# A change to a kernel

A Trainium2 kernel in Tile for eight cores. Each change is traced through the code before it is run; then its result is given, and at the end why.

## The reference

~~~python
import numpy as np
import jax
import jax.numpy as jnp
def _softmax(x, axis=-1):
    return jax.nn.softmax(x, axis=axis)
def _gelu(x):
    return jax.nn.gelu(x, approximate=True)
def _silu(x):
    return jax.nn.silu(x)
def _sigmoid(x):
    return jax.nn.sigmoid(x)
def _layernorm(x, axis=-1, eps=1e-05):
    m = jnp.mean(x, axis=axis, keepdims=True)
    v = jnp.var(x, axis=axis, keepdims=True)
    return (x - m) / jnp.sqrt(v + eps)
def _scatter_add(tgt, idx, src, axis=0):
    return tgt.at[idx].add(src)
def _segment_sum(src, seg, n):
    return jax.ops.segment_sum(src, seg, n)
kernel_name = 'mk_prb_d1_jaxref_r4_5a2ba7'
def setup_float32(seed: int=0):
    np.random.seed(seed)
    _w = jnp.asarray
    def _L0_attn_setup():
        import jax, jax.numpy as jnp
        import numpy as np
        DIM = 512
        N_HEADS = 16
        KV_RANK = 128
        NOPE = 128
        ROPE = 64
        VDIM = 128
        QK_HEAD = NOPE + ROPE
        THETA = 10000.0
        EPS = 1e-06
        SCALE = QK_HEAD ** (-0.5)
        NEG_INF = -1e+30
        def precompute_freqs(seq_len, head_dim, theta=THETA):
            freqs = 1.0 / theta ** (np.arange(0, head_dim, 2, dtype=np.float32) / head_dim)
            ang = np.outer(np.arange(seq_len, dtype=np.float32), freqs)
            return (jnp.asarray(np.cos(ang)), jnp.asarray(np.sin(ang)))
        def apply_rope(x, cos, sin):
            x2 = x.reshape(*x.shape[:-1], -1, 2)
            x0, x1 = (x2[..., 0], x2[..., 1])
            c = cos[None, :, None, :]
            s = sin[None, :, None, :]
            r0 = x0 * c - x1 * s
            r1 = x0 * s + x1 * c
            return jnp.stack([r0, r1], axis=-1).reshape(x.shape)
        def rmsnorm(x, w, eps=EPS):
            rms = jnp.sqrt(jnp.mean(x * x, axis=-1, keepdims=True) + eps)
            return x / rms * w
        key = jax.random.key(0)
        ks = jax.random.split(key, 5)
        B, S = (2, 512)
        sc = lambda n: 1.0 / np.sqrt(n)
        return {'x': jax.random.normal(ks[0], (B, S, DIM), jnp.float32), 'wq': jax.random.normal(ks[1], (N_HEADS * QK_HEAD, DIM), jnp.float32) * sc(DIM), 'wkv_a': jax.random.normal(ks[2], (KV_RANK + ROPE, DIM), jnp.float32) * sc(DIM), 'wkv_b': jax.random.normal(ks[3], (N_HEADS * (NOPE + VDIM), KV_RANK), jnp.float32) * sc(KV_RANK), 'wo': jax.random.normal(ks[4], (DIM, N_HEADS * VDIM), jnp.float32) * sc(N_HEADS * VDIM), 'kv_norm_w': jnp.ones((KV_RANK,), jnp.float32)}
    _L0_attn_in = _L0_attn_setup()
    def _L0_ffn_setup():
        import jax, jax.numpy as jnp
        import numpy as np
        B, S, D_IN, D_OUT = (4, 512, 512, 512)
        EPS = 1e-10
        key = jax.random.key(0)
        kx, kw, kb = jax.random.split(key, 3)
        x = jax.random.normal(kx, (B, S, D_IN), dtype=jnp.float32)
        weight = jax.random.normal(kw, (D_OUT, D_IN), dtype=jnp.float32) * 0.02
        bias = jax.random.normal(kb, (D_OUT,), dtype=jnp.float32) * 0.02
        return {'x': x, 'weight': weight, 'bias': bias}
    _L0_ffn_in = _L0_ffn_setup()
    _d = {'L0_attn_x': _L0_attn_in['x'], 'L0_attn_wq': _L0_attn_in['wq'], 'L0_attn_wkv_a': _L0_attn_in['wkv_a'], 'L0_attn_wkv_b': _L0_attn_in['wkv_b'], 'L0_attn_wo': _L0_attn_in['wo'], 'L0_attn_kv_norm_w': _L0_attn_in['kv_norm_w'], 'L0_ffn_weight': _L0_ffn_in['weight'], 'L0_ffn_bias': _L0_ffn_in['bias']}
    _x0 = _d['L0_attn_x']
    _d['L0_attn_x'] = jax.random.normal(jax.random.fold_in(jax.random.key(0), 1), (1, 2048, 512), dtype=_x0.dtype)
    del _x0
    return _d
def reference_float32(L0_attn_x, L0_attn_wq, L0_attn_wkv_a, L0_attn_wkv_b, L0_attn_wo, L0_attn_kv_norm_w, L0_ffn_weight, L0_ffn_bias):
    def _L0_attn_ref(x, wq, wkv_a, wkv_b, wo, kv_norm_w):
        import jax, jax.numpy as jnp
        import numpy as np
        DIM = 512
        N_HEADS = 16
        KV_RANK = 128
        NOPE = 128
        ROPE = 64
        VDIM = 128
        QK_HEAD = NOPE + ROPE
        THETA = 10000.0
        EPS = 1e-06
        SCALE = QK_HEAD ** (-0.5)
        NEG_INF = -1e+30
        def precompute_freqs(seq_len, head_dim, theta=THETA):
            freqs = 1.0 / theta ** (np.arange(0, head_dim, 2, dtype=np.float32) / head_dim)
            ang = np.outer(np.arange(seq_len, dtype=np.float32), freqs)
            return (jnp.asarray(np.cos(ang)), jnp.asarray(np.sin(ang)))
        def apply_rope(x, cos, sin):
            x2 = x.reshape(*x.shape[:-1], -1, 2)
            x0, x1 = (x2[..., 0], x2[..., 1])
            c = cos[None, :, None, :]
            s = sin[None, :, None, :]
            r0 = x0 * c - x1 * s
            r1 = x0 * s + x1 * c
            return jnp.stack([r0, r1], axis=-1).reshape(x.shape)
        def rmsnorm(x, w, eps=EPS):
            rms = jnp.sqrt(jnp.mean(x * x, axis=-1, keepdims=True) + eps)
            return x / rms * w
        B, S, _ = x.shape
        cos, sin = precompute_freqs(S, ROPE)
        q = (x @ wq.T).reshape(B, S, N_HEADS, QK_HEAD)
        q_nope, q_pe = (q[..., :NOPE], q[..., NOPE:])
        q_pe = apply_rope(q_pe, cos, sin)
        kv = x @ wkv_a.T
        kv_lat, k_pe = (kv[..., :KV_RANK], kv[..., KV_RANK:])
        k_pe = apply_rope(k_pe[:, :, None, :], cos, sin)[:, :, 0, :]
        wkv_b_h = wkv_b.reshape(N_HEADS, NOPE + VDIM, KV_RANK)
        q_lat = jnp.einsum('bshd,hdc->bshc', q_nope, wkv_b_h[:, :NOPE])
        kv_cache = rmsnorm(kv_lat, kv_norm_w)
        scores = (jnp.einsum('bshc,btc->bsht', q_lat, kv_cache) + jnp.einsum('bshr,btr->bsht', q_pe, k_pe)) * SCALE
        causal = jnp.tril(jnp.ones((S, S), bool))
        scores = jnp.where(causal[None, :, None, :], scores, NEG_INF)
        attn = jax.nn.softmax(scores, axis=-1)
        out_lat = jnp.einsum('bsht,btc->bshc', attn, kv_cache)
        out = jnp.einsum('bshc,hdc->bshd', out_lat, wkv_b_h[:, NOPE:])
        return out.reshape(B, S, N_HEADS * VDIM) @ wo.T
    def _L0_ffn_ref(x, weight, bias):
        import jax, jax.numpy as jnp
        import numpy as np
        B, S, D_IN, D_OUT = (4, 512, 512, 512)
        EPS = 1e-10
        scale = jnp.mean(jnp.abs(weight))
        w_t = jnp.clip(jnp.round(weight / (scale + EPS)), -1.0, 1.0)
        w_ste = weight + jax.lax.stop_gradient(w_t * scale - weight)
        return jnp.einsum('bsi,oi->bso', x, w_ste) + bias
    x = L0_attn_x
    xn = _layernorm(x, axis=-1)
    x = x + _L0_attn_ref(xn, L0_attn_wq, L0_attn_wkv_a, L0_attn_wkv_b, L0_attn_wo, L0_attn_kv_norm_w) + _L0_ffn_ref(xn, L0_ffn_weight, L0_ffn_bias)
    return x
_drawn_inputs = setup_float32
def setup_float32(seed=0):
    import zlib
    import numpy as np
    out = dict(_drawn_inputs(seed))
    spreads = {'L0_attn_kv_norm_w': (1.0, 0.2)}
    factors = {'L0_ffn_bias': 3.017}
    for name, (base, spread) in spreads.items():
        noise = np.random.default_rng([zlib.crc32(name.encode()), seed]).standard_normal(out[name].shape)
        drawn = base * np.exp(spread * noise) if base else spread * noise
        out[name] = jnp.asarray(drawn.astype(out[name].dtype))
    for name, factor in factors.items():
        out[name] = (out[name] * factor).astype(out[name].dtype)
    return out
def setup_inputs():
    return {k: jnp.asarray(v).astype(jnp.bfloat16) for k, v in setup_float32(0).items()}
def reference(**inputs):
    out = reference_float32(**{k: v.astype(jnp.float32) for k, v in inputs.items()})
    return jax.tree.map(lambda v: v.astype(jnp.bfloat16), out)
~~~

## The kernel

This version passes the check below. Lines that stand in the diff are not repeated here, as marked.

~~~python
import numpy as np
import concourse.bass as bass
from concourse import mybir
BF = mybir.dt.bfloat16
F32 = mybir.dt.float32
ALU = mybir.AluOpType
ACTF = mybir.ActivationFunctionType
AX = mybir.AxisListType
ET = mybir.EngineType
S, D, H = 2048, 512, 16
NOPE, ROPE, KV = 128, 64, 128
QKH = NOPE + ROPE
SCALE = float(QKH ** -0.5)
GROUPS = [list(range(8))]
def input_shard_spec():
    ax = ("core_a", "core_b", "hbm")
    return {"L0_attn_wo": (None, ax), "L0_attn_wq": (ax, None), "L0_attn_wkv_b": (ax, None)}
def _tables():
    bf = mybir.dt.np(BF)
    freqs = 1.0 / 10000.0 ** (np.arange(0, ROPE, 2, dtype=np.float32) / ROPE)
    ang = np.outer(np.arange(S, dtype=np.float32), freqs).astype(np.float32)
    cos, sin = np.cos(ang), np.sin(ang)
    c2 = np.repeat(cos, 2, axis=1)
    s2 = np.repeat(sin, 2, axis=1)
    s2[:, 0::2] *= -1.0
    cr = c2.reshape(256, 8, 64)
    sr = s2.reshape(256, 8, 64)
    qt = np.zeros((8, 128, 2, 256), np.float32)
    kt = np.zeros((8, 128, 2, 2, 64), np.float32)
    for r in range(8):
        for u in range(2):
            qt[r, 64 * u:64 * u + 64, 0] = cr[:, r].T
            qt[r, 64 * u:64 * u + 64, 1] = sr[:, r].T
        kt[r, :, 0] = cr[:, r].reshape(2, 128, 64).transpose(1, 0, 2)
        kt[r, :, 1] = sr[:, r].reshape(2, 128, 64).transpose(1, 0, 2)
    mask = np.zeros((8, 128, 16), np.float32)
    for r in range(8):
        for rr in range(8):
            for i in range(16):
                for ii in range(16):
                    mask[r, rr * 16 + i, ii] = 1.0 if (8 * i + rr) <= (8 * ii + r) else 0.0
    ident = np.eye(128, dtype=np.float32)
    perm = np.zeros((128, 128), np.float32)
    for p in range(128):
        perm[p, p ^ 1] = 1.0
    cst = np.concatenate([ident, perm], axis=1)
    pos = (8 * np.arange(128).reshape(8, 1, 16) + np.arange(8).reshape(1, 8, 1)).reshape(1024).astype(np.float32)
    own = (8 * np.arange(128).reshape(1, 128, 1) + np.arange(8).reshape(8, 1, 1)).astype(np.float32)
    return qt.astype(bf), kt, mask.astype(bf), cst.astype(bf), pos, own
def kernel(tc, ins, outs):
    with tc.manual_schedule():
        _kernel(tc, ins, outs)
def _kernel(tc, ins, outs):
    nc = tc.nc
    x, wq = ins["L0_attn_x"], ins["L0_attn_wq"]
    wkva, wkvb, wo = ins["L0_attn_wkv_a"], ins["L0_attn_wkv_b"], ins["L0_attn_wo"]
    kvw, fw, fb = ins["L0_attn_kv_norm_w"], ins["L0_ffn_weight"], ins["L0_ffn_bias"]
    out = outs[0]
    qt_np, kt_np, mask_np, cst_np, pos_np, own_np = _tables()
    qt_d = nc.inline_tensor(qt_np, name="qtab")
    kt_d = nc.inline_tensor(kt_np, name="ktab")
    mask_d = nc.inline_tensor(mask_np, name="masktab")
    cst_d = nc.inline_tensor(cst_np, name="csttab")
    pos_d = nc.inline_tensor(pos_np, name="postab")
    own_d = nc.inline_tensor(own_np, name="owntab")
    with tc.sbuf_pool(name="sb", bufs=1) as sb, tc.psum_pool(name="ps", bufs=1) as pp:
        def T(shape, dt, name, bufs=1):
            return sb.tile(shape, dt, name=name, tag=name, bufs=bufs)
        def PS(tag, shape, dt=F32):
            return pp.tile(shape, dt, name="ps_" + tag, tag=tag, bufs=2 if tag == "sc" else 1)
        cst = T([128, 256], BF, "cst")
        ident, perm = cst[:, 0:128], cst[:, 128:256]
        wbo = T([128, 2, 2, 128], BF, "wbo")
        wqn = T([128, 2, 512], BF, "wqn")
        wqp = T([128, 512], BF, "wqp")
        wa = T([128, 2, 512], BF, "wa")
        x_sb = T([128, 2, 512], BF, "x_sb")
        kt = T([128, 2, 2, 64], F32, "kt")
        qt = T([128, 2, 256], BF, "qt")
        mask = T([128, 16], BF, "mask")
        kvw_b = T([128, 128], BF, "kvw_b")
        wo_sb = T([128, 4, 256], BF, "wo_sb")
        fw_sb = T([128, 4, 512], BF, "fw_sb")
        fb_b = T([128, 512], BF, "fb_b")
        wqv = wq[:, :].rearrange("(h e) i -> e h i", e=QKH)
        nc.scalar.dma_start(out=wbo[:], in_=wkvb[:, :].rearrange("(h two d) k -> d h two k", h=2, two=2))
        nc.scalar.dma_start(out=wqn[:], in_=wqv[0:128])
        nc.scalar.dma_start(out=cst[:], in_=cst_d[:, :])
        pid = nc.sync.partition_id()
        xv = x[0].rearrange("(b p r) d -> r p b d", b=2, r=8)
        nc.sync.dma_start(out=x_sb[:], in_=xv[bass.ds(pid, 1)][0])
        nc.gpsimd.dma_start(out=wqp[0:64], in_=wqv[128:192, 0])
        nc.gpsimd.dma_start(out=wqp[64:128], in_=wqv[128:192, 1])
        nc.gpsimd.dma_start(out=wa[:, 0], in_=wkva[0:128, :])
# ... lines 95 to 105 stand in the diff
        nc.vector.memset(ones[:], 1.0)
        nc.vector.memset(onesf[:], 1.0)
        nc.vector.memset(mhalf[:], -0.5)
        wp = [T([128, 8, 512], BF, "wp%d" % u) for u in range(2)]
        wqpT = T([128, 8, 512], BF, "wqpT")
        kall = T([128, 8, 512], BF, "kall")
        wov = T([128, 8, 1024], BF, "wov")
        ccm = tc.collective(replica_groups=GROUPS, shared_outs=[wp[0][:], wp[1][:], wqpT[:], kall[:], wov[:]], sems=5)
        cc = ccm.__enter__()
        def bcast(k, dst, src):
# ... lines 116 to 127 stand in the diff
            nc.tensor.transpose(pt[:, 128 * k:128 * k + 128], wqp[:, 128 * k:128 * k + 128], ident)
        nc.scalar.copy(wqpm[:], pt[:])
        w_wp0 = bcast(0, wp[0], wpm[0])
        w_wp1 = bcast(1, wp[1], wpm[1])
        w_pe = bcast(2, wqpT, wqpm)
        waT = T([128, 4, 192], BF, "waT")
        pt = PS("y", [128, 4, 256], BF)
        for k in range(4):
            nc.tensor.transpose(pt[:, k, 0:128], wa[:, 0, 128 * k:128 * k + 128], ident)
            nc.tensor.transpose(pt[:, k, 128:192], wa[0:64, 1, 128 * k:128 * k + 128], ident[0:64, 0:64])
        nc.scalar.copy(waT[:], pt[:, :, 0:192])
        st = T([128, 2, 6], F32, "st")
        mv = T([128, 2, 2], F32, "mv")
        rstd = T([128, 2], F32, "rstd")
        xn = T([128, 2, 512], BF, "xn")
        xnT = T([128, 4, 256], BF, "xnT")
        for b in range(2):
            nc.vector.bn_stats(out=st[:, b], in_=x_sb[:, b])
        for b in range(2):
            nc.vector.bn_aggr(out=mv[:, b], in_=st[:, b])
        nc.vector.tensor_single_scalar(rstd[:], mv[:, :, 1], 1e-5, ALU.add)
# ... lines 149 to 160 stand in the diff
                nc.tensor.transpose(pt[:, k], xn[:, b, 128 * k:128 * k + 128], ident)
            if b == 0:
                nc.vector.tensor_copy(xnT[:, :, 0:128], pt[:])
            else:
                nc.scalar.copy(xnT[:, :, 128:256], pt[:])
        kvp = PS("av", [128, 2, 512])
        for b in range(2):
            for k in range(4):
                nc.tensor.matmul(kvp[:, b, 0:192], xnT[:, k, 128 * b:128 * b + 128], waT[:, k], start=k == 0, stop=k == 3)
        ss = T([128, 2], F32, "ss")
        junk = T([128, 2048], F32, "junk")
        rr = T([128, 2], F32, "rr")
        kvn = T([128, 2, 128], BF, "kvn")
        kr1 = T([128, 2, 64], F32, "kr1")
        kr2 = T([128, 2, 64], F32, "kr2")
# ... lines 176 to 215 stand in the diff
                for k in range(4):
# ... lines 217 to 240 stand in the diff
                p = 4 * c2 + jj
# ... lines 242 to 292 stand in the diff
                madd = T([128, 16], F32, "madd")
                nc.sync.dma_start(out=thr[:], in_=own_d[:, :, :][bass.ds(pid, 1)][0])
# ... lines 295 to 303 stand in the diff
                for q in range(8):
                    u, p = q // 4, 4 * un["g"] + q % 4
                    hs = slice(64 * u, 64 * u + 64)
                    for c in range(nch):
                        ps = PS("l", [128, 512])
                        nc.tensor.matmul(ps[:], qT[:, 8 * u + p, a:a + 128], kT[:, 0, 4 * c:4 * c + 4].rearrange("c j r i -> c (j r i)"), start=True, stop=False)
                        nc.tensor.matmul(ps[:], qpe[hs, p, a:a + 128], kT[hs, 1, 4 * c:4 * c + 4].rearrange("c j r i -> c (j r i)"), start=False, stop=True)
                        d = c - (nch - 2)
                        if d >= 0:
                            nc.vector.tensor_tensor(ps[:], ps[:], pos[:, 512 * d:512 * d + 512], ALU.add)
                        nc.vector.tensor_reduce(mx[:, q, c:c + 1], ps[:], AX.X, ALU.max)
                m = T([128, 8], F32, "m", bufs=2)
                nc.vector.tensor_reduce(m[:], mx[:, :, 0:nch], AX.X, ALU.max)
# ... lines 317 to 400 stand in the diff
                bad = T([128, 1], F32, "bad")
                lf = lall[:].rearrange("p a b -> p (a b)")
                nc.vector.tensor_single_scalar(ok[:], lf, LOW, ALU.is_ge)
                nc.vector.tensor_single_scalar(ok2[:], lf, HIGH, ALU.is_le)
# ... lines 405 to 410 stand in the diff
                fa = T([128, 8, 8], F32, "fa")
                nc.vector.tensor_copy(fm[:], fp[:, 0:1].to_broadcast([128, 8]))
                with tc.collective(replica_groups=GROUPS, shared_outs=[fa[:]], sems=1) as c2:
                    (rs,) = c2.sems
                    inc = c2.remote_dma_broadcast_einops(fa[:], fm[:], remote_sem=rs, repeat="R p f -> S p R f")
                    c2.wait_inc(rs, inc, acquire=[fa[:]])
# ... lines 417 to 456 stand in the diff
            nc.vector.memset(fr[:], 1.0)
        flag = nc.values_load(fr[0:1, 0:1].bitcast(mybir.dt.int32))
        with tc.If(flag != 0):
            attend(True)
~~~

## The check

Each version is built for the chip and then run in the instruction-level simulator with its race detector on. The run must end, and the outputs must be finite and agree with the reference within bounds. A version can fail by a data race, a semaphore race, a deadlock, NaN or inf, wrong values, a read of memory that it has not written, or a refusal by the build. The simulator fills memory that was never written with NaN and refuses most reads of bytes that still belong to an earlier tile. Tile gives a tile its slot at its first write; tiles of one tag take their slots in the order in which the code first writes them, while other ready work may be reordered; a deadlock over slots is found when the kernel is built.

## Change 1, to the kernel above

~~~diff
--- before.py
+++ after.py
@@ -95,11 +95,6 @@
         nc.gpsimd.dma_start(out=wa[0:64, 1], in_=wkva[128:192, :])
         nc.sync.dma_start(out=kt[:], in_=kt_d[:, :, :, :, :][bass.ds(pid, 1)][0])
         nc.sync.dma_start(out=kvw_b[:], in_=kvw[:].unsqueeze(0).to_broadcast([128, 128]))
-        nc.sync.dma_start(out=fw_sb[:], in_=fw[:, :].rearrange("(b p) i -> p b i", p=128))
-        nc.sync.dma_start(out=wo_sb[:], in_=wo[:, :].rearrange("(b p) e -> p b e", p=128))
-        nc.sync.dma_start(out=qt[:], in_=qt_d[:, :, :, :][bass.ds(pid, 1)][0])
-        nc.sync.dma_start(out=mask[:], in_=mask_d[:, :, :][bass.ds(pid, 1)][0])
-        nc.sync.dma_start(out=fb_b[:], in_=fb[:].unsqueeze(0).to_broadcast([128, 512]))
         ones = T([128, 128], BF, "ones")
         onesf = T([128, 128], F32, "onesf")
         mhalf = T([128, 2], F32, "mhalf")
@@ -116,12 +111,11 @@
             inc = cc.remote_dma_broadcast_einops(dst[:], src[:], remote_sem=cc.sems[k], repeat="R p f -> S p R f")
             return lambda: cc.wait_inc(cc.sems[k], inc, acquire=[dst[:]])
         wpm = [T([128, 512], BF, "wpm%d" % u) for u in range(2)]
-        pw = PS("sc", [128, 2, 4, 128])
         for u in range(2):
+            pw = PS("sc", [128, 4, 128])
             for k in range(4):
-                nc.tensor.matmul(pw[:, u, k], wqn[:, u, 128 * k:128 * k + 128], wbo[:, u, 0], start=True, stop=True)
-        nc.vector.tensor_copy(wpm[0][:], pw[:, 0].rearrange("p k c -> p (k c)"))
-        nc.scalar.copy(wpm[1][:], pw[:, 1].rearrange("p k c -> p (k c)"))
+                nc.tensor.matmul(pw[:, k], wqn[:, u, 128 * k:128 * k + 128], wbo[:, u, 0], start=True, stop=True)
+            (nc.scalar.copy if u == 0 else nc.vector.tensor_copy)(wpm[u][:], pw[:].rearrange("p k c -> p (k c)"))
         wqpm = T([128, 512], BF, "wqpm")
         pt = PS("l", [128, 512], BF)
         for k in range(4):
@@ -149,12 +143,6 @@
         nc.gpsimd.tensor_tensor(rstd[:], rstd[:], mhalf[:], ALU.pow)
         for b in range(2):
             nc.vector.tensor_scalar(xn[:, b], x_sb[:, b], mv[:, b, 0:1], rstd[:, b:b + 1], ALU.subtract, ALU.mult)
-        woT = T([128, 2, 512], BF, "woT")
-        pt = PS("l", [128, 2, 512], BF)
-        for hh in range(2):
-            for b in range(4):
-                nc.tensor.transpose(pt[:, hh, 128 * b:128 * b + 128], wo_sb[:, b, 128 * hh:128 * hh + 128], ident)
-        nc.scalar.copy(woT[:], pt[:])
         for b in range(2):
             pt = PS("sc", [128, 4, 128], BF)
             for k in range(4):
@@ -176,40 +164,20 @@
         kpe = T([128, 2, 2, 64], BF, "kpe")
         for b in range(2):
             nc.scalar.activation(junk[:, 0:128], kvp[:, b, 0:128], ACTF.Square, accum_out=ss[:, b:b + 1])
-        nc.vector.tensor_scalar(rr[:], ss[:], 1.0 / 128.0, 1e-6, ALU.mult, ALU.add)
-        nc.gpsimd.tensor_tensor(rr[:], rr[:], mhalf[:], ALU.pow)
         kp = kvp[:, :, 128:192]
         kp2 = kp.rearrange("p b (k two) -> p b k two", two=2)
         kr2v = kr2[:].rearrange("p b (k two) -> p b k two", two=2)
         sv = kt[:, 1].rearrange("p b (k two) -> p b k two", two=2)
         nc.vector.tensor_tensor(kr1[:], kp, kt[:, 0], ALU.mult)
+        nc.vector.tensor_scalar(rr[:], ss[:], 1.0 / 128.0, 1e-6, ALU.mult, ALU.add)
+        nc.gpsimd.tensor_tensor(rr[:], rr[:], mhalf[:], ALU.pow)
         nc.vector.tensor_tensor(kr2v[:, :, :, 0], kp2[:, :, :, 1], sv[:, :, :, 0], ALU.mult)
         nc.vector.tensor_tensor(kr2v[:, :, :, 1], kp2[:, :, :, 0], sv[:, :, :, 1], ALU.mult)
         nc.vector.tensor_tensor(kpe[:], kr1[:].unsqueeze(2).to_broadcast([128, 2, 2, 64]), kr2[:].unsqueeze(2).to_broadcast([128, 2, 2, 64]), ALU.add)
         for b in range(2):
             nc.vector.scalar_tensor_tensor(kvn[:, b], kvp[:, b, 0:128], rr[:, b:b + 1], kvw_b[:], ALU.mult, ALU.mult)
-        pv = PS("sc", [128, 2, 512])
-        for hh in range(2):
-            nc.tensor.matmul(pv[:, hh], wbo[:, hh, 1], woT[:, hh], start=True, stop=True)
-        wvm = T([128, 1024], BF, "wvm")
-        nc.scalar.copy(wvm[:], pv[:].rearrange("p h o -> p (h o)"))
-        kmine = T([128, 512], BF, "kmine")
-        pt = PS("l", [128, 4, 128], BF)
-        for b in range(2):
-            nc.tensor.transpose(pt[:, 2 + b], kpe[:, b].rearrange("p u e -> p (u e)"), ident)
-        for b in range(2):
-            nc.tensor.transpose(pt[:, b], kvn[:, b], ident)
-        nc.vector.tensor_copy(kmine[:], pt[:].rearrange("p a t -> p (a t)"))
-        w_k = bcast(3, kall, kmine)
-        w_ov = bcast(4, wov, wvm)
-        w_wp0()
-        w_wp1()
-        w_pe()
-        w_k()
-        w_ov()
-        ccm.__exit__(None, None, None)
         qT = T([128, 16, 256], BF, "qT")
-        for c4 in range(4):
+        def qchunk(c4):
             pq = PS("sc", [128, 4, 256])
             for jj in range(4):
                 u, p = divmod(4 * c4 + jj, 8)
@@ -217,24 +185,38 @@
                     nc.tensor.matmul(pq[:, jj], wp[u][:, p, 128 * k:128 * k + 128], xnT[:, k], start=k == 0, stop=k == 3)
             nc.vector.tensor_copy(qT[:, 4 * c4:4 * c4 + 2], pq[:, 0:2])
             nc.scalar.copy(qT[:, 4 * c4 + 2:4 * c4 + 4], pq[:, 2:4])
-        fwf = fw_sb[:].rearrange("p b i -> p (b i)")
-        ab = T([128, 1], F32, "ab")
-        nc.scalar.activation(junk[:], fwf, ACTF.Abs, accum_out=ab[:])
-        pb = PS("y", [128, 512])
-        nc.tensor.matmul(pb[:, 0:1], onesf[:], ab[:], start=True, stop=True)
-        scl = T([128, 3], F32, "scl")
-        nc.vector.tensor_single_scalar(scl[:, 0:1], pb[:, 0:1], 1.0 / (512 * 512), ALU.mult)
-        nc.vector.tensor_scalar(scl[:, 1:2], scl[:, 0:1], 1e-10, 0.5, ALU.add, ALU.mult)
-        nc.vector.tensor_single_scalar(scl[:, 2:3], scl[:, 1:2], -1.0, ALU.mult)
-        wneg = T([128, 2048], BF, "wneg")
-        wt = T([128, 2048], BF, "wt")
-        nc.vector.tensor_scalar(wneg[:], fwf, scl[:, 2:3], None, ALU.is_lt)
-        nc.vector.tensor_scalar(wt[:], fwf, scl[:, 1:2], None, ALU.is_gt)
-        nc.vector.tensor_tensor(wt[:], wt[:], wneg[:], ALU.subtract)
+        w_wp0()
+        qchunk(0)
+        kmine = T([128, 512], BF, "kmine")
+        pt = PS("l", [128, 4, 128], BF)
+        for b in range(2):
+            nc.tensor.transpose(pt[:, 2 + b], kpe[:, b].rearrange("p u e -> p (u e)"), ident)
+        for b in range(2):
+            nc.tensor.transpose(pt[:, b], kvn[:, b], ident)
+        nc.vector.tensor_copy(kmine[:], pt[:].rearrange("p a t -> p (a t)"))
+        w_k = bcast(3, kall, kmine)
+        w_wp1()
+        w_pe()
+        w_k()
+        nc.gpsimd.dma_start(out=wo_sb[:], in_=wo[:, :].rearrange("(b p) e -> p b e", p=128))
+        nc.gpsimd.dma_start(out=fw_sb[:], in_=fw[:, :].rearrange("(b p) i -> p b i", p=128))
+        nc.gpsimd.dma_start(out=fb_b[:], in_=fb[:].unsqueeze(0).to_broadcast([128, 512]))
+        nc.sync.dma_start(out=qt[:], in_=qt_d[:, :, :, :][bass.ds(pid, 1)][0])
+        nc.sync.dma_start(out=mask[:], in_=mask_d[:, :, :][bass.ds(pid, 1)][0])
+        qchunk(1)
+        qchunk(2)
+        qchunk(3)
+        kT = T([128, 2, 16, 8, 16], BF, "kT")
+        for a in range(2):
+            for hj in range(2):
+                src = kall[:, :, 256 * a + 128 * hj:256 * a + 128 * hj + 128].rearrange("c r (j i) -> c j r i", i=16)
+                nc.vector.tensor_copy(kT[:, a, 8 * hj:8 * hj + 8], src)
+        def kblk(a, j):
+            return kT[:, a, j].rearrange("c r i -> c (r i)")
         qr = T([128, 8, 256], BF, "qr")
         qa = T([128, 8, 256], BF, "qa")
         qpe = T([128, 8, 256], BF, "qpe")
-        for c2 in range(2):
+        def qpe_proj(c2):
             pq = PS("sc", [128, 4, 256])
             sl = slice(4 * c2, 4 * c2 + 4)
             for jj in range(4):
@@ -242,51 +224,83 @@
                 for k in range(4):
                     nc.tensor.matmul(pq[:, jj], wqpT[:, p, 128 * k:128 * k + 128], xnT[:, k], start=k == 0, stop=k == 3)
             nc.scalar.copy(qr[:, sl], pq[:])
+            nc.vector.tensor_tensor(qa[:, sl], qr[:, sl], qt[:, 0:1].to_broadcast([128, 4, 256]), ALU.mult)
+        def qpe_rot(c2):
+            for hf in range(2):
+                sl = slice(4 * c2 + 2 * hf, 4 * c2 + 2 * hf + 2)
+                pq2 = PS("l" if hf == 0 else "y", [128, 2, 256])
+                nc.tensor.matmul(pq2[:], perm, qr[:, sl], start=True, stop=True)
+                nc.vector.tensor_tensor(qpe[:, sl], pq2[:], qt[:, 1:2].to_broadcast([128, 2, 256]), ALU.mult)
+                nc.vector.tensor_tensor(qpe[:, sl], qpe[:, sl], qa[:, sl], ALU.add)
+        qpe_proj(0)
+        qpe_proj(1)
+        kvt = T([128, 16, 128], BF, "kvt")
+        pt = PS("sc", [128, 16, 128], BF)
+        qpe_rot(0)
+        for j in range(16):
+            nc.tensor.transpose(pt[:, j], kblk(0, j), ident)
+        nc.scalar.copy(kvt[:], pt[:])
+        woT = T([128, 2, 512], BF, "woT")
+        wvm = T([128, 1024], BF, "wvm")
+        ab = T([128, 1], F32, "ab")
+        scl = T([128, 3], F32, "scl")
+        wneg = T([128, 2048], BF, "wneg")
+        wt = T([128, 2048], BF, "wt")
         wtT = T([128, 4, 512], BF, "wtT")
-        for k in range(4):
-            pt = PS("l" if k % 2 == 0 else "y", [128, 512], BF)
+        xb = T([128, 2, 512], F32, "xb")
+        fwf = fw_sb[:].rearrange("p b i -> p (b i)")
+        def fill_woT():
+            pt = PS("av", [128, 2, 512], BF)
+            for hh in range(2):
+                for b in range(4):
+                    nc.tensor.transpose(pt[:, hh, 128 * b:128 * b + 128], wo_sb[:, b, 128 * hh:128 * hh + 128], ident)
+            nc.vector.tensor_copy(woT[:], pt[:])
+        def fill_wov():
+            pv = PS("av", [128, 2, 512])
+            for hh in range(2):
+                nc.tensor.matmul(pv[:, hh], wbo[:, hh, 1], woT[:, hh], start=True, stop=True)
+            nc.vector.tensor_copy(wvm[:], pv[:].rearrange("p h o -> p (h o)"))
+            bcast(4, wov, wvm)()
+            ccm.__exit__(None, None, None)
+            for b in range(2):
+                nc.gpsimd.tensor_tensor(xb[:, b], x_sb[:, b], fb_b[:], ALU.add)
+        def fill_abs():
+            nc.scalar.activation(junk[:], fwf, ACTF.Abs, accum_out=ab[:])
+        def fill_scale():
+            pb = PS("l", [128, 512])
+            nc.tensor.matmul(pb[:, 0:1], onesf[:], ab[:], start=True, stop=True)
+            nc.vector.tensor_single_scalar(scl[:, 0:1], pb[:, 0:1], 1.0 / (512 * 512), ALU.mult)
+            nc.vector.tensor_scalar(scl[:, 1:2], scl[:, 0:1], 1e-10, 0.5, ALU.add, ALU.mult)
+            nc.vector.tensor_single_scalar(scl[:, 2:3], scl[:, 1:2], -1.0, ALU.mult)
+            nc.vector.tensor_scalar(wneg[:], fwf, scl[:, 2:3], scl[:, 0:1], ALU.is_lt, ALU.mult)
+        def fill_tern():
+            nc.vector.tensor_scalar(wt[:], fwf, scl[:, 1:2], scl[:, 0:1], ALU.is_gt, ALU.mult)
+        def fill_tern2():
+            nc.vector.tensor_tensor(wt[:], wt[:], wneg[:], ALU.subtract)
+        def fill_wtT(k):
+            pt = PS("l", [128, 512], BF)
             for b in range(4):
                 nc.tensor.transpose(pt[:, 128 * b:128 * b + 128], wt[:, 512 * b + 128 * k:512 * b + 128 * k + 128], ident)
-            nc.scalar.copy(wtT[:, k], pt[:])
-        for c2 in range(2):
-            sl = slice(4 * c2, 4 * c2 + 4)
-            pq2 = PS("sc", [128, 4, 256])
-            for jj in range(0, 4, 2):
-                nc.tensor.matmul(pq2[:, jj:jj + 2], perm, qr[:, 4 * c2 + jj:4 * c2 + jj + 2], start=True, stop=True)
-            nc.vector.tensor_tensor(qa[:, sl], qr[:, sl], qt[:, 0:1].to_broadcast([128, 4, 256]), ALU.mult)
-            nc.vector.tensor_tensor(qpe[:, sl], pq2[:], qt[:, 1:2].to_broadcast([128, 4, 256]), ALU.mult)
-            nc.vector.tensor_tensor(qpe[:, sl], qpe[:, sl], qa[:, sl], ALU.add)
-        kT = T([128, 2, 16, 8, 16], BF, "kT")
-        for a in range(2):
-            for hj in range(2):
-                src = kall[:, :, 256 * a + 128 * hj:256 * a + 128 * hj + 128].rearrange("c r (j i) -> c j r i", i=16)
-                nc.vector.tensor_copy(kT[:, a, 8 * hj:8 * hj + 8], src)
-        def kblk(a, j):
-            return kT[:, a, j].rearrange("c r i -> c (r i)")
-        xb = T([128, 2, 512], F32, "xb")
-        base = T([128, 2, 512], F32, "base")
-        pf = PS("av", [128, 2, 512])
-        for b in range(2):
-            nc.gpsimd.tensor_tensor(xb[:, b], x_sb[:, b], fb_b[:], ALU.add)
-            for k in range(4):
-                nc.tensor.matmul(pf[:, b], xnT[:, k, 128 * b:128 * b + 128], wtT[:, k], start=k == 0, stop=k == 3)
-        kvt = T([128, 16, 128], BF, "kvt")
-        pt = PS("sc", [128, 16, 128], BF)
-        for j in range(16):
-            nc.tensor.transpose(pt[:, j], kblk(0, j), ident)
-        nc.scalar.copy(kvt[:, 0:8], pt[:, 0:8])
-        nc.vector.tensor_copy(kvt[:, 8:16], pt[:, 8:16])
-        for b in range(2):
-            nc.vector.scalar_tensor_tensor(base[:, b], pf[:, b], scl[:, 0:1], xb[:, b], ALU.mult, ALU.add)
+            nc.vector.tensor_copy(wtT[:, k], pt[:])
         LOW, HIGH = 1e-20, 1e20
         lall = T([128, 4, 8], F32, "lall")
         ov = out[0].rearrange("(c p r) o -> c p r o", c=2, r=8)
         def attend(safe):
-            units = []
+            units, slots = [], []
             for ch in (1, 0):
                 for g in range(2):
-                    units.append(dict(i=len(units), ch=ch, g=g, nb=8 * (ch + 1), p={}))
-            batches = [(un, (j, j + 1)) for un in units for j in range(0, un["nb"], 2)]
+                    un = dict(i=len(units), ch=ch, g=g)
+                    units.append(un)
+                    d = 8 * ch
+                    groups = [(j,) for j in range(d + 1)] + [(d + 1, d + 7), (d + 2, d + 6), (d + 3, d + 5), (d + 4,)]
+                    un["last"] = len(slots) + len(groups) - 1
+                    for gi, js in enumerate(groups):
+                        blks, off = [], 0
+                        for j in js:
+                            o = max(0, 16 * (j - d))
+                            blks.append((j, o, 128 - o, off, j >= d))
+                            off += 4 * (128 - o)
+                        slots.append(dict(un=un, blks=blks, n=off, first=gi == 0, last=gi == len(groups) - 1))
             if safe:
                 thr = T([128, 1], F32, "thr")
                 pos = T([128, 1024], F32, "junk")
@@ -295,9 +309,6 @@
                 nc.sync.dma_start(out=pos[:], in_=pos_d[:].unsqueeze(0).to_broadcast([128, 1024]))
                 nc.vector.tensor_scalar(pos[:], pos[:], thr[:, 0:1], -1e30, ALU.is_gt, ALU.mult)
                 nc.vector.tensor_scalar(madd[:], mask[:], -1.0, 1e30, ALU.add, ALU.mult)
-            def rows(un, j):
-                a = 128 * un["ch"]
-                return max(a, 16 * j) - a
             def rowmax(un):
                 a, nch = 128 * un["ch"], 2 * (un["ch"] + 1)
                 mx = T([128, 8, 4], F32, "mx", bufs=2)
@@ -317,84 +328,97 @@
                 nc.vector.tensor_single_scalar(m[:], m[:], -1.0, ALU.mult)
                 un["nm"] = T([128, 8, 128], BF, "nm", bufs=2)
                 nc.vector.tensor_tensor(un["nm"][:], ident.unsqueeze(1).to_broadcast([128, 8, 128]), m[:].unsqueeze(2).to_broadcast([128, 8, 128]), ALU.mult)
-            def nope(un, j):
-                g, a, o = un["g"], 128 * un["ch"], rows(un, j)
-                sc = PS("sc", [128, 2, 4, 128])
-                for u in range(2):
-                    nc.tensor.matmul(sc[:, u, :, o:], kblk(0, j), qT[:, 8 * u + 4 * g:8 * u + 4 * g + 4, a + o:a + 128], start=True, stop=False)
-                    if safe:
-                        nc.tensor.matmul(sc[:, u, :, o:], ones[:], un["nm"][:, 4 * u:4 * u + 4, o:], start=False, stop=False)
-                return sc
-            def rope(un, j, sc):
-                g, a, o = un["g"], 128 * un["ch"], rows(un, j)
-                for u in range(2):
-                    hs = slice(64 * u, 64 * u + 64)
-                    nc.tensor.matmul(sc[:, u, :, o:], kblk(1, j)[hs], qpe[hs, 4 * g:4 * g + 4, a + o:a + 128], start=False, stop=True)
-            def soft(un, j, sc):
-                a, o = 128 * un["ch"], rows(un, j)
-                pt = T([128, 2, 4, 128], BF, "pT", bufs=7)
-                if safe and 16 * j >= a:
-                    sv8 = sc[:].rearrange("p u q s -> p (u q) s")[:, :, o:o + 16]
-                    nc.vector.tensor_tensor(sv8, sv8, madd[:].unsqueeze(1).to_broadcast([128, 8, 16]), ALU.add)
-                nc.scalar.activation(pt[:, :, :, o:], sc[:, :, :, o:], ACTF.Exp, scale=SCALE)
-                if 16 * j >= a and not safe:
-                    pv8 = pt[:].rearrange("p u q s -> p (u q) s")[:, :, o:o + 16]
-                    nc.vector.tensor_tensor(pv8, pv8, mask[:].unsqueeze(1).to_broadcast([128, 8, 16]), ALU.mult)
-                un["p"][j] = pt
-                if j == 0:
+            def nope(sl):
+                un = sl["un"]
+                g, a = un["g"], 128 * un["ch"]
+                sc = PS("sc", [128, 2, 512])
+                for j, o, w, off, diag in sl["blks"]:
+                    for u in range(2):
+                        dst = sc[:, u, off:off + 4 * w]
+                        nc.tensor.matmul(dst, kblk(0, j), qT[:, 8 * u + 4 * g:8 * u + 4 * g + 4, a + o:a + 128], start=off == 0, stop=False, skip_group_check=True)
+                        if safe:
+                            nc.tensor.matmul(dst, ones[:], un["nm"][:, 4 * u:4 * u + 4, o:], start=False, stop=False, skip_group_check=True)
+                sl["sc"] = sc
+            def rope(sl):
+                un = sl["un"]
+                g, a = un["g"], 128 * un["ch"]
+                for j, o, w, off, diag in sl["blks"]:
+                    for u in range(2):
+                        hs = slice(64 * u, 64 * u + 64)
+                        nc.tensor.matmul(sl["sc"][:, u, off:off + 4 * w], kblk(1, j)[hs], qpe[hs, 4 * g:4 * g + 4, a + o:a + 128], start=False, stop=True, skip_group_check=True)
+            def soft(sl):
+                un, sc, n = sl["un"], sl["sc"], sl["n"]
+                pt = T([128, 2, 512], BF, "pT", bufs=9)
+                sl["p"] = pt
+                def view(t, w, off):
+                    return t[:, :, off:off + 4 * w].rearrange("p u (q s) -> p u q s", q=4)
+                if safe:
+                    for j, o, w, off, diag in sl["blks"]:
+                        if diag:
+                            v = view(sc, w, off)[:, :, :, 0:16]
+                            for u in range(2):
+                                nc.vector.tensor_tensor(v[:, u], v[:, u], madd[:].unsqueeze(1).to_broadcast([128, 4, 16]), ALU.add)
+                nc.scalar.activation(pt[:, :, 0:n], sc[:, :, 0:n], ACTF.Exp, scale=SCALE)
+                if sl["first"]:
                     un["acc"] = T([128, 2, 4, 128], BF, "acc", bufs=2)
-                    nc.vector.tensor_copy(un["acc"][:], pt[:])
-                else:
+                for j, o, w, off, diag in sl["blks"]:
+                    v = view(pt, w, off)
+                    if diag and not safe:
+                        nc.vector.tensor_tensor(v[:, :, :, 0:16], v[:, :, :, 0:16], mask[:].unsqueeze(1).unsqueeze(1).to_broadcast([128, 2, 4, 16]), ALU.mult)
                     ac = un["acc"]
-                    nc.vector.tensor_tensor(ac[:, :, :, o:], ac[:, :, :, o:], pt[:, :, :, o:], ALU.add)
-            def av(un, j):
-                if j == 0:
+                    if j == 0:
+                        nc.vector.tensor_copy(ac[:], v)
+                    else:
+                        nc.vector.tensor_tensor(ac[:, :, :, o:], ac[:, :, :, o:], v, ALU.add)
+            def av(sl):
+                un = sl["un"]
+                if sl["first"]:
                     un["av"] = PS("av", [128, 2, 4, 128])
-                o = rows(un, j)
-                for u in range(2):
-                    nc.tensor.matmul(un["av"][:, u, :, o:], kvt[:, j], un["p"][j][:, u, :, o:], start=j == 0, stop=j == un["nb"] - 1, skip_group_check=True)
+                for j, o, w, off, diag in sl["blks"]:
+                    for u in range(2):
+                        nc.tensor.matmul(un["av"][:, u, :, o:], kvt[:, j], sl["p"][:, u, off:off + 4 * w].rearrange("p (q s) -> p q s", q=4), start=j == 0, stop=sl["last"], skip_group_check=True)
+                if sl["last"]:
+                    un["ob"] = T([128, 2, 4, 128], BF, "ob", bufs=2)
+                    nc.scalar.copy(un["ob"][:], un["av"][:])
             def norm1(un):
                 i = un["i"]
                 lp = PS("l", [128, 8])
                 for q in range(8):
                     nc.tensor.matmul(lp[:, q:q + 1], un["acc"][:, q // 4, q % 4], ones[:, 0:1], start=True, stop=True)
                 nc.vector.tensor_copy(lall[:, i], lp[:])
-                rc = T([128, 8], F32, "rc", bufs=2)
-                nc.vector.reciprocal(rc[:], lall[:, i])
-                dg = T([128, 8, 128], BF, "dg", bufs=2)
-                nc.vector.tensor_tensor(dg[:], ident.unsqueeze(1).to_broadcast([128, 8, 128]), rc[:].unsqueeze(2).to_broadcast([128, 8, 128]), ALU.mult)
-                un["dg"] = dg
-            def norm2(un):
-                rb = T([128, 2, 512], F32, "rb", bufs=1)
+                rc = T([128, 8], BF, "rc", bufs=2)
+                with nc.allow_low_precision("bf16 weights"):
+                    nc.vector.reciprocal(rc[:], lall[:, i])
+                un["dg"] = T([128, 8, 128], BF, "dg", bufs=2)
                 for u in range(2):
-                    rp = PS("l", [128, 512])
-                    nc.tensor.matmul(rp[:], ones[:], un["dg"][:, 4 * u:4 * u + 4].rearrange("p q s -> p (q s)"), start=True, stop=True)
-                    nc.scalar.copy(rb[:, u], rp[:])
-                un["rb"] = rb
-            def norm3(un):
-                un["on"] = T([128, 2, 4, 128], BF, "on", bufs=2)
-                for u in range(2):
-                    nc.vector.tensor_tensor(un["on"][:, u], un["av"][:, u], un["rb"][:, u].rearrange("p (q s) -> p q s", q=4), ALU.mult)
+                    nc.vector.tensor_tensor(un["dg"][:, 4 * u:4 * u + 4], ident.unsqueeze(1).to_broadcast([128, 4, 128]), rc[:, 4 * u:4 * u + 4].unsqueeze(2).to_broadcast([128, 4, 128]), ALU.mult)
+            def norm2(un, u, tag="l"):
+                if u == 0:
+                    un["on"] = T([128, 2, 4, 128], BF, "on", bufs=2)
+                rp = PS(tag, [128, 512])
+                nc.tensor.matmul(rp[:], ones[:], un["dg"][:, 4 * u:4 * u + 4].rearrange("p q s -> p (q s)"), start=True, stop=True)
+                nc.vector.tensor_tensor(un["on"][:, u], un["ob"][:, u], rp[:].rearrange("p (q s) -> p q s", q=4), ALU.mult)
             ystate = {}
-            def oproj(un):
+            def ffn(ch):
+                y = ystate[ch] = PS("y", [128, 512])
+                for k in range(4):
+                    nc.tensor.matmul(y[:], xnT[:, k, 128 * ch:128 * ch + 128], wtT[:, k], start=k == 0, stop=False)
+            def oproj(un, u, cols=None):
                 ch, g = un["ch"], un["g"]
-                if g == 0:
-                    ystate[ch] = PS("y", [128, 512])
                 y = ystate[ch]
-                for u in range(2):
-                    for pq_ in range(4):
-                        p = 4 * g + pq_
-                        nc.tensor.matmul(y[:], un["on"][:, u, pq_], wov[:, p, 512 * u:512 * u + 512],
-                                         start=(g == 0 and u == 0 and pq_ == 0), stop=(g == 1 and u == 1 and pq_ == 3))
-                if g == 1:
-                    ym = T([128, 512], BF, "ym", bufs=2)
-                    nc.vector.tensor_tensor(ym[:], y[:], base[:, ch], ALU.add)
-                    ya = T([128, 8, 512], BF, "ya", bufs=2)
-                    with tc.collective(replica_groups=GROUPS, shared_outs=[ya[:]], sems=1) as c2:
-                        (rs,) = c2.sems
-                        inc = c2.remote_dma_broadcast_einops(ya[:], ym[:], remote_sem=rs, repeat="R p f -> S p R f")
-                        c2.wait_inc(rs, inc, acquire=[ya[:]])
-                    nc.sync.dma_start(out=ov[ch], in_=ya[:])
+                for pq_ in range(4):
+                    p = 4 * g + pq_
+                    nc.tensor.matmul(y[:], un["on"][:, u, pq_], wov[:, p, 512 * u:512 * u + 512],
+                                     start=False, stop=(g == 1 and u == 1 and pq_ == 3))
+            def finish(ch):
+                ym = T([128, 512], BF, "ym", bufs=2)
+                nc.vector.tensor_tensor(ym[:], ystate[ch][:], xb[:, ch], ALU.add)
+                ya = T([128, 8, 512], BF, "ya", bufs=2)
+                with tc.collective(replica_groups=GROUPS, shared_outs=[ya[:]], sems=1) as c2:
+                    (rs,) = c2.sems
+                    inc = c2.remote_dma_broadcast_einops(ya[:], ym[:], remote_sem=rs, repeat="R p f -> S p R f")
+                    c2.wait_inc(rs, inc, acquire=[ya[:]])
+                nc.sync.dma_start(out=ov[ch], in_=ya[:])
             def flags():
                 ok = T([128, 32], F32, "ok")
                 ok2 = T([128, 32], F32, "ok2")
@@ -405,6 +429,8 @@
                 nc.vector.tensor_tensor(ok[:], ok[:], ok2[:], ALU.mult)
                 nc.vector.tensor_reduce(bad[:], ok[:], AX.X, ALU.add)
                 nc.vector.tensor_single_scalar(bad[:], bad[:], 31.5, ALU.is_lt)
+                return bad
+            def flags2(bad):
                 fp = PS("l", [128, 8])
                 nc.tensor.matmul(fp[:, 0:1], onesf[:], bad[:], start=True, stop=True)
                 fm = T([128, 8], F32, "fm")
@@ -417,40 +443,69 @@
                 fr = T([128, 1], F32, "fr")
                 nc.vector.tensor_reduce(fr[:], fa[:].rearrange("p r f -> p (r f)"), AX.X, ALU.max)
                 return fr
-            nbt = len(batches)
-            fr = None
-            for i in range(nbt + 3):
-                cur = batches[i] if i < nbt else None
-                lag = batches[i - 2] if 2 <= i < nbt + 2 else None
-                first = lag is not None and lag[1][0] == 0
-                tiles = {}
-                if safe and cur and cur[1][0] == 0:
-                    rowmax(cur[0])
-                if lag and not first:
-                    av(lag[0], lag[1][0])
-                if cur:
-                    tiles[0] = nope(cur[0], cur[1][0])
-                if lag and not first:
-                    av(lag[0], lag[1][1])
-                if cur:
-                    tiles[1] = nope(cur[0], cur[1][1])
-                    for k in range(2):
-                        rope(cur[0], cur[1][k], tiles[k])
-                    for k in range(2):
-                        soft(cur[0], cur[1][k], tiles[k])
-                if first:
-                    av(lag[0], lag[1][0])
-                    av(lag[0], lag[1][1])
-                if 1 <= i <= nbt and batches[i - 1][1][1] == batches[i - 1][0]["nb"] - 1:
-                    norm1(batches[i - 1][0])
-                    if batches[i - 1][0]["i"] == 3 and not safe:
-                        fr = flags()
-                if lag and lag[1][1] == lag[0]["nb"] - 1:
-                    norm2(lag[0])
-                    norm3(lag[0])
-                if 3 <= i and batches[i - 3][1][1] == batches[i - 3][0]["nb"] - 1:
-                    oproj(batches[i - 3][0])
-            return fr
+            nit = len(slots) // 2
+            fills, post = {}, {}
+            def at(d, i, f, *args):
+                d.setdefault(i, []).append(lambda: f(*args))
+            if not safe:
+                at(fills, 0, fill_woT)
+                at(fills, 1, fill_wov)
+                at(fills, 1, qpe_rot, 1)
+                at(post, 2, fill_abs)
+                at(fills, 4, fill_scale)
+                at(post, 4, fill_tern)
+                at(post, 5, fill_tern2)
+                for k in range(4):
+                    at(fills, 6, fill_wtT, k) if k < 2 else at(fills, 7, fill_wtT, k)
+            at(fills, 8, ffn, 1)
+            for un in units[:3]:
+                e = un["last"] // 2
+                at(post, e + 1, norm1, un)
+                at(fills, e + 2, norm2, un, 0)
+                at(fills, e + 3, norm2, un, 1)
+                at(fills, e + 3, oproj, un, 0)
+                at(fills, e + 4, oproj, un, 1)
+                if un["i"] == 1:
+                    at(fills, e + 4, finish, 1)
+                    at(fills, e + 5, ffn, 0)
+            backlog, last_av = [], None
+            for i in range(nit + 2):
+                cur = slots[2 * i:2 * i + 2] if i < nit else []
+                if safe:
+                    for sl in cur:
+                        if sl["first"]:
+                            rowmax(sl["un"])
+                if i >= 2:
+                    backlog += slots[2 * (i - 2):2 * (i - 2) + 2]
+                done, stop = 0, False
+                while backlog and (done < 3 or i >= nit):
+                    if i < nit and done and backlog[0]["first"]:
+                        break
+                    av(backlog.pop(0))
+                    done += 1
+                for f in fills.pop(i, []):
+                    f()
+                for sl in cur:
+                    nope(sl)
+                for sl in cur:
+                    rope(sl)
+                for f in post.pop(i, []):
+                    f()
+                for sl in cur:
+                    soft(sl)
+            assert not backlog
+            un = units[3]
+            norm1(un)
+            for i in sorted(fills):
+                for f in fills[i]:
+                    f()
+            norm2(un, 0)
+            norm2(un, 1, "sc")
+            bad = None if safe else flags()
+            oproj(un, 0)
+            oproj(un, 1)
+            finish(0)
+            return None if safe else flags2(bad)
         FORCE = False
         fr = attend(False)
         if FORCE:
~~~

### Trace

1. Hunks in order.
 - Loads of `fw_sb`, `wo_sb`, `qt`, `mask`, `fb_b` leave their old place.
 - `pw` becomes two `"sc"` tiles.
 - `woT` leaves the early part. The `rr` lines move below `kr1`.
 - `pv`/`wvm`, `kmine` and the waits are rearranged. `qchunk` becomes a function.
 - The loads return after `w_k()`, three of them on gpsimd.
 - `kT` moves up; rope is split into `qpe_proj`/`qpe_rot`.
 - The FFN and `wov` work becomes `fill_*`; `base` goes and `wt` now carries the scale.
 - `attend` uses slots of packed blocks, `pT` with 9 bufs, a new `ob`, `norm2(un, u, tag)`, `ffn`, `finish`, `flags2` and a loop with `fills`/`post`.

2. Moved loads. Who reads them before they are written? `qt` is first read in `qpe_proj(0)`, `mask` in `soft`, `wo_sb` in `fill_woT`, `fw_sb` in `fill_abs`, `fb_b` in `fill_wov`. All stand later in the text than the `dma_start` lines, under the same tile names, so Tile's read-after-write tracking applies.

3. `pw`: [128,4,128] fp32 is 2048 B, one bank. Four matmuls with `start=True` each clear the bank's bits, but each is complete alone, and only bits are cleared, as the Trainium skill's PSUM page states. The data stays. `wpm[0]` and `wpm[1]` are both filled before `bcast(0)` and `bcast(1)`.

4. Waits. `w_wp0()` now precedes `bcast(3, ...)`. Can cores block each other? Broadcasts 0 to 2 are issued by every core before any wait, and none depends on a received tile. `bcast(3)` needs `kmine`, from local `kpe` and `kvn`. `bcast(4)` needs `wvm`, from local `wbo` and `woT`. Each of the five semaphores keeps one broadcast and one wait. `qchunk(0)` and `qchunk(1)` have 4*c4+jj in 0..7, so u=0 and only `wp[0]`; `qchunk(2)` and `qchunk(3)` use `wp[1]` after `w_wp1()`. `wqpT` follows `w_pe()`, `kT` follows `w_k()`. `ccm.__exit__` runs in iteration 1, ahead of the first inner collective (`finish(1)`).

5. Rope. `qpe_rot(0)` writes `qpe[:, 0:4]` as 0:2 and 2:4; `qpe_rot(1)` writes 4:8 at fill 1. Unit 0 has g=0 and reads 0:4. The first g=1 slot is 13, iteration 6. Each `pq2` is 512 fp32, one bank. The multiply has one PSUM input.

6. Slots by hand.
 - ch=1, d=8: j=0..8 alone, then (9,15), (10,14), (11,13), (12): 13 slots.
 - ch=0, d=0: (0), (1,7), (2,6), (3,5), (4): 5 slots.
 - Units cover slots 0-12, 13-25, 26-30 and 31-35. The total is 36, so nit=18.
 - Widths: (9,15) gives 112+16, offsets 0 and 448, n=512. (10,14) gives 96+32, (11,13) gives 80+48, (12) gives 64 and n=256.

7. Does the packed second block accumulate on stale data? Bank u is opened by `start=off == 0`, which clears the whole bank's bits. The second block is at columns 448:512 with `start=False`, its bits clear, so it overwrites; `rope` then adds. Row halves `hs` map u=0 to the first bank and u=1 to the second, so no two row tiles share a bank. The exponential reads `0:n`, all written.

8. The operand `dst` is [128,4w] against a moving [128,4,w]. Element counts agree (448 and 448), and the columns are in the same order. Whether the builder demands equal ranks is not settled by a printed line: `av` reshapes its operand, `nope` does not. The Trainium skill does not say. It remains a small open risk.

9. Vector views. `v` has strides 512, w, 1: three free dims, not mergeable. `kpe` in the passing code takes `kr1` with steps 64, 0, 1, also three free dims in a `tensor_tensor`, so the form is encodable. Mask columns `0:16` of each block correspond to queries o..o+15. `acc` is begun by j=0 at full width, so every element is initialised.

10. Loop schedule. At i=2, slots 0 and 1 go through `av`. At i=8, slots 12 and 13 join: 12 runs, then `backlog[0]["first"]` breaks, leaving 13. At i=9: 13, 14, 15, exactly three. At i=15: 26, 27. At i=17: 30, then a break. At i=18: 31, 32, 33; at i=19: 34, 35. The backlog is empty, so the assertion holds. Live `pT` at i=8 is at most slots 13 to 17, five of nine.

11. `av` has one slot. Is it rewritten before it is read? The last `av` of a unit is followed in the text by `nc.scalar.copy(un["ob"][:], ...)`, before the next unit's first `av`. The copy depends only on earlier PE work, so no cycle arises. `fill_woT` and `fill_wov` use `"av"` at i=0 and 1, before unit 0 at i=2.

12. Fills with e = 6, 12, 15.
 - Unit 0: norm1 post 7; norm2 at fills 8 and 9; oproj at 9 and 10.
 - Unit 1: post 13; norm2 at 14 and 15; oproj at 15 and 16; `finish(1)` at 16, `ffn(0)` at 17.
 - Unit 2: post 16; norm2 at 17 and 18; oproj at 18 and 19.
 - `ffn(1)` at 8 precedes oproj at 9. The `ob` of units 0, 1 and 2 is written at i=8, 14, 17, ahead of fills in the same iteration.
 - `range(20)` reaches 19, so nothing is dropped.

13. `"y"`: `qpe_rot(1)` at 1, `ffn(1)` at 8 through `finish(1)` at 16, then `ffn(0)` at 17. Only k=0 has `start=True`, so oproj adds. `"l"` tiles are each consumed by a DVE instruction before the next one is written.

14. Values. `wneg` and `wt` are 0 or the scale in bf16, a relative rounding below 0.4 percent on the FFN term; `xb` is added in `finish`. `rc` in bf16 stands under `allow_low_precision`; `dg` was already bf16. `ob` adds one bf16 rounding. These are small beside bf16 output rounding.

15. Safe pass: `wov`, `xb`, `wtT` and `kvt` persist from the first call. `rowmax` for unit 1 comes at i=6 before slot 12's `nope`, but `nm` has two slots. `madd` is added in PSUM to fp32 words, legal for VectorE. `pos` again uses `"junk"`, last read by `fill_abs`.

16. Space: `pT` +4 KiB, `ob` +4 KiB, `rb` −4 KiB, `base` −4 KiB: no meaningful growth. PSUM: sc 4 banks, av 2, l 1, y 1, together 8.

17. Weighing: no fault was established. The riskiest new access is the packed second block in `sc`, closed by `start=off == 0`, whose clear covers the whole bank. The remaining doubt is the rank difference in step 8, which would show as a build refusal. The forecast is that it will pass.

Verdict before the run: it passes the check (chance of passing: 77 in 100).

### Result

The version passed the check.

## Why change 1 passed

A near version gave wrong values:

~~~text
AssertionError: relative error 4.242242e-02 > 2e-2
assert 0.04242241617538847 < 0.02
~~~

From that version to this one:

~~~diff
--- before.py
+++ after.py
@@ -336,5 +336,5 @@
                     for u in range(2):
                         dst = sc[:, u, off:off + 4 * w]
-                        nc.tensor.matmul(dst, kblk(0, j), qT[:, 8 * u + 4 * g:8 * u + 4 * g + 4, a + o:a + 128], start=True, stop=False, skip_group_check=True)
+                        nc.tensor.matmul(dst, kblk(0, j), qT[:, 8 * u + 4 * g:8 * u + 4 * g + 4, a + o:a + 128], start=off == 0, stop=False, skip_group_check=True)
                         if safe:
                             nc.tensor.matmul(dst, ones[:], un["nm"][:, 4 * u:4 * u + 4, o:], start=False, stop=False, skip_group_check=True)
~~~

The easiest place to break is a packed slot. In unit 0, `(9, 15)` puts block 9 in columns 0:448 and block 15 in 448:512 of the same bank. `nope` handles both blocks before `rope` adds to either.

The Trainium skill's PSUM page gives the deciding rule. A matmul that opens a group clears the written-bits of the whole 2 KiB bank on the quadrants it writes. A later matmul without that flag adds where the bit is set and overwrites where it is clear. `start=off == 0` opens the bank only for block 9. Block 15 finds clear bits and overwrites, then both `rope` matmuls, with `start=False`, add.

In the near version `start=True` for block 15 clears block 9's bits. The `rope` matmul on 0:448 then replaces the q_nope score instead of adding. Only the first block of a pair is hurt, in three of 13 slots for `ch` 1 and three of five for `ch` 0. The values stay finite, which fits the relative error 4.242242e-02 against 2e-2. The message names no matmul, but the differing line is the only difference.

The earlier kernel gave each block its own `sc` tile, one bank per `u`, so `start=True` was harmless there.

On a chip. No chip run of this version is shown, and a pass in the simulator leaves that open.

The trace in hindsight. The forecast was right, and step 7 decided it: it names the whole-bank clear, the second block's overwrite and the add by `rope`. Four side claims are false.
- Step 9, "not mergeable": in the full `v` the four runs of `w` columns are contiguous, so its last two dims merge; the mask slice `v[:, :, :, 0:16]` with `w` above 16 and below 128 does keep three free dims, and the conclusion stands.
- Step 11, "depends only on earlier PE work": `ob` has `bufs=2`, so unit 2's copy also waits for unit 0's `norm2` reads on VectorE. Those come earlier, so there is still no cycle.
- Step 13, "each consumed by a DVE instruction": the `"l"` tile behind `wqpm` is read by `nc.scalar.copy`.
- Step 15, "last read by `fill_abs`": `fill_abs` writes `junk`; its input is `fwf`.

Step 8 left the differing ranks open as a guess about the builder; the pass shows that the build accepts them.

To carry over. When several score blocks are packed into one PSUM bank and a second round of matmuls accumulates on all of them, check that only the first matmul in that bank sets `start`, because each start clears the bits of the whole bank on the quadrants it writes.
